# A change to a kernel

A Trainium2 kernel in raw Bass. Each change is traced through the code before it is run; then its result is given, and at the end why.

## The inputs

From the reference program:

~~~python
kernel_name = 'mk_early_fusion_embed_d1_tok_img256_r4_84b7fb'
~~~

The reference program's inputs, by name, type and shape:

~~~text
x: float32 [64, 3, 96, 96]
x_txt: int32 [64, 77]
L0_tok_W: float32 [64, 768]
L0_tok_b: float32 [64]
L0_txt_emb: float32 [64, 128]
L0_txt_W_upd: float32 [128, 128]
L0_txt_b_upd: float32 [128]
L0_txt_W_f: float32 [128, 128]
L0_txt_b_f: float32 [128]
L0_txt_decay_param: float32 [1]
L0_txt_norm_g: float32 [128]
L0_txt_norm_b: float32 [128]
L0_txt_cms_ln_g: float32 [4, 128]
L0_txt_cms_ln_b: float32 [4, 128]
L0_txt_cms_W1: float32 [4, 128, 512]
L0_txt_cms_b1: float32 [4, 512]
L0_txt_cms_W2: float32 [4, 512, 128]
L0_txt_cms_b2: float32 [4, 128]
L0_txt_head_W: float32 [128, 64]
L0_txt_head_b: float32 [64]
L0_attn_fw_W_in: float32 [64, 256]
L0_attn_fw_conv_w: float32 [128, 4]
L0_attn_fw_conv_b: float32 [128]
L0_attn_fw_W_x: float32 [128, 48]
L0_attn_fw_W_dt: float32 [16, 128]
L0_attn_fw_b_dt: float32 [128]
L0_attn_fw_A_log: float32 [128, 16]
L0_attn_fw_D: float32 [128]
L0_attn_fw_W_out: float32 [128, 64]
L0_attn_bw_W_in: float32 [64, 256]
L0_attn_bw_conv_w: float32 [128, 4]
L0_attn_bw_conv_b: float32 [128]
L0_attn_bw_W_x: float32 [128, 48]
L0_attn_bw_W_dt: float32 [16, 128]
L0_attn_bw_b_dt: float32 [128]
L0_attn_bw_A_log: float32 [128, 16]
L0_attn_bw_D: float32 [128]
L0_attn_bw_W_out: float32 [128, 64]
L0_attn_merge_W: float32 [128, 64]
L0_ffn_Wq_pk: float32 [64, 512]
L0_ffn_pk_keys: float32 [2, 64, 8, 32]
L0_ffn_Wq: float32 [64, 512]
L0_ffn_keys_table: float32 [32768, 64]
L0_ffn_values_table: float32 [32768, 64]
L0_ffn_Wo: float32 [512, 64]
~~~

## The kernel

This version passes the check below. Parts that the changes do not touch are left out, as marked.

~~~python
from contextlib import ExitStack
import numpy as np
import concourse.bass as bass
from concourse import mybir
ALU = mybir.AluOpType
ACT = mybir.ActivationFunctionType
AX = mybir.AxisListType
F32 = mybir.dt.float32
BF16 = mybir.dt.bfloat16
I32 = mybir.dt.int32
U32 = mybir.dt.uint32
B = 64
NI, NT = 36, 77
T = NI + NT
KC = 6
E = 64
# ... lines 17 to 19 left out
FC = 4
NS = 16
# ... lines 22 to 24 left out
H = 8
NK = 64
TOP = 16
KV = 2 * E
CA, CB = 4 * TOP, 12 * 4
CAND = CA + CB
LOWEST = -3.0e38
# ... lines 32 to 40 stand in the diff
LOG_MAX = 87.0
COLS = ['b_upd', 'b_f', 'norm_g', 'norm_b', 'decay', 'eps', 'iota']
WIDE = [('ident', DM), ('mean128', DM), ('w_upd', DM), ('w_f', DM),
        ('w1', LAYERS * FC * DM), ('w2', LAYERS * FC * DM), ('head_w', E), ('tok_w', KC * E),
# ... lines 45 to 51 stand in the diff
    at, out = 0, {}
    for name, n in parts:
        out[name] = (at, n)
        at += n
    return out, at
WIDE_AT, WIDE_N = offsets(WIDE)
SLIM_AT, SLIM_N = offsets(SLIM)
class Signal:
    def __init__(self, sem, steps):
        self.sem, self.steps, self.next = sem, steps, 0
    def at(self, b, step):
        return self.sem, b * len(self.steps) + self.steps.index(step) + 1
    def of(self, step):
        assert self.steps[self.next] == step, (self.steps[self.next], step)
        self.next = (self.next + 1) % len(self.steps)
        return self.sem, 1
class LoopTurn:
# ... lines 69 to 75 stand in the diff
def each(*names):
    return [f"{n}{i}" for i in range(LAYERS) for n in names]
def fused_embed_kernel(nc, x, tokens, wide_d, slim_d, table, out):
    with ExitStack() as ctx:
        def sb(name, shape, dt=F32):
            return ctx.enter_context(nc.sbuf_tensor(name, shape, dt))
        def bank(name):
            return ctx.enter_context(nc.psum_tensor(name, [128, 512], F32))
        def signal(name, steps):
            return Signal(ctx.enter_context(nc.semaphore(name)), steps)
        def sem(name):
            return ctx.enter_context(nc.semaphore(name))
        wide = sb("wide", [128, WIDE_N])
        slim = sb("slim", [64, SLIM_N])
        def W(name):
            a, n = WIDE_AT[name]
            return wide[:, a:a + n]
# ... lines 93 to 95 left out
        def col(name, i=0):
            a, _ = WIDE_AT[name]
            return wide[:, a + i:a + i + 1]
        def scol(name):
            a, _ = SLIM_AT[name]
            return slim[:, a:a + 1]
        ident = W('ident')
# ... lines 103 to 109 left out
        merge = S('merge').rearrange("p (r n) -> p r n", r=2)
# ... lines 111 to 113 left out
        wo = W('wo').rearrange("p (h n) -> p h n", h=H)
# ... lines 115 to 134 left out
        decay_e = sb("decay_e", [128, 3])
        hT = sb("hT", [64, T])
        nT = sb("nT", [64, 2, T])
        xpad = sb("xpad", [128, 2, TAPS - 1 + T])
        pre = sb("pre", [128, 4, T])
        gate = sb("gate", [128, 4, T])
        act = sb("act", [128, 4, T])
        xbc = sb("xbc", [128, 2, T])
# ... lines 143 to 156 stand in the diff
        sims = sb("sims", [T, 2 * H, NK])
        left = sb("left", [T, 2 * H, NK])
        topv = sb("topv", [T, 2, H, TOP])
        topi = sb("topi", [T, 2, H, TOP], U32)
        spare = state[:, :, :, :].rearrange("p r n t -> p (r n t)")
        cand = spare[0:T, 0:H * CAND].rearrange("t (h c) -> t h c", h=H)
        cleft = left[:, :, :].rearrange("t g k -> t (g k)")[:, 0:H * CAND].rearrange("t (h c) -> t h c", h=H)
        best = sb("best", [T, H, TOP])
        pos = sb("pos", [T, H, TOP], U32)
        hi_a = sb("hi_a", [T, H * TOP], U32)
# ... lines 167 to 191 stand in the diff
        mix_bank, wide_bank = bank("mix_bank"), bank("wide_bank")
# ... lines 193 to 207 stand in the diff
        out_sent = [sem(f"out_sent{p}") for p in range(2)]
        setup_v = sem("setup_v")
        setup_a = sem("setup_a")
        text_v = signal("text_v", ["tokens", "onehot", "mask", "keep", "mem_in", "mems", "x", "center", "scaled", "x_n"]
                        + each("center", "scaled", "h", "x"))
        text_a = signal("text_a", ["embed", "square", "log", "rstd"] + each("square", "log", "rstd", "gelu"))
# ... lines 214 to 223 left out
        mix_a = signal("mix_a", ["stream", "square", "log", "rstd", "pad", "z", "gate_e", "gate_l", "gate", "dt_low", "dt_pre", "abs",
                                 "exp", "dt_log"]
                       + [f"decay_{d}{g}" for d in "fb" for g in range(NS // NG)]
                       + ["o", "square2", "log2", "rstd2"])
        mix_p = signal("mix_p", ["mean", "var", "xz", "dt_low", "dt_pre"]
# ... lines 229 to 236 stand in the diff
                                 "wsum", "wrec", "wts", "rows", "spread"])
        sum_p = signal("sum_p", [f"c{c}" for c in range(len(CHUNKS))])
        sum_a = signal("sum_a", ["low", "high"])
        att_p = signal("att_p", ["sim", "vw", "turn", "out"])
        att_v = signal("att_v", ["masked", "max", "less", "sum", "rec", "probs"])
        att_a = signal("att_a", ["exp", "vw", "turn", "out"])
        block = ctx.enter_context(nc.Block())
        def turn(stages, n, i):
# ... lines 245 to 247 left out
            last, this, after, next2 = ((b - 1, 1 - p, i - 1 + p), (b, p, i), (b + 1, 1 - p, i + p), (b + 2, p, i + 1))
# ... lines 249 to 271 left out
        def first(b, n=1):
            return isinstance(b, int) and b < n
        @block.sync
        def _(sp):
            sp.dma_start(wide[:, :], wide_d).then_inc(weights_in, 16)
            sp.dma_start(slim[:, :], slim_d).then_inc(weights_in, 16)
            token_rows = tokens.rearrange("(b o) t -> b o t", o=1)
            def load(b, p):
                sp.dma_start(xin[:, p, :, :], x[b]).then_inc(x_in[p], 16)
# ... lines 281 to 286 stand in the diff
                    sp.wait_ge(*text_p.at(i * 2 + p, "stream"))
# ... lines 288 to 302 stand in the diff
            gather(1, 1)
            with g.Fori(1, B // 2) as i:
                gather(i * 2, 0)
                gather(i * 2 + 1, 1)
# ... lines 307 to 312 stand in the diff
            v.wait_ge(setup_a, 1)
            v.tensor_scalar(decay_e[:, 1:2], decay_e[:, 0:1], 1.0, None, ALU.add).then_inc(setup_v, 1)
            v.wait_ge(setup_v, 2)
            v.reciprocal(decay_e[:, 2:3], decay_e[:, 1:2]).then_inc(setup_v, 1)
            v.wait_ge(setup_v, 3)
            v.tensor_scalar(decay_e[:, 0:1], decay_e[:, 2:3], -1.0, None, ALU.add).then_inc(setup_v, 1)
            v.tensor_scalar(a_neg[:, :], a_neg[:, :], -1.0, None, ALU.mult).then_inc(setup_v, 1)
            v.wait_ge(setup_v, 5)
            decay_less = decay_e[:, 0:1]
            def text(b, p, k):
# ... lines 323 to 327 left out
                v.tensor_scalar(onehot[:, :], tok_f[0:64, :], col('iota')[0:64], None,
                                ALU.is_equal).then_inc(*text_v.of("onehot"))
                v.tensor_scalar(mask[:, :], tok_f[:, :], 0.0, None, ALU.not_equal).then_inc(*text_v.of("mask"))
                v.wait_ge(*text_v.at(b, "mask"))
                v.tensor_scalar(keep[:, :], mask[:, :], decay_less, 1.0, ALU.mult, ALU.add).then_inc(*text_v.of("keep"))
                yield
                v.wait_ge(*text_p.at(b, "u"))
                v.scalar_tensor_tensor(out=mem_in[:, :], in0=text_bank[:, 128:128 + NT], scalar=col('b_upd'),
                                       in1=mask[:, :], op0=ALU.add, op1=ALU.mult).then_inc(*text_v.of("mem_in"))
                v.wait_ge(*text_v.at(b, "mem_in"))
                v.tensor_tensor_scan(mems[:, :], keep[:, :], mem_in[:, :], 0.0, ALU.mult,
                                     ALU.add).then_inc(*text_v.of("mems"))
                yield
                v.wait_ge(*text_p.at(b, "f"))
                v.scalar_tensor_tensor(out=xt[:, :], in0=text_bank[:, 256:256 + NT], scalar=col('b_f'), in1=xe[:, :],
                                       op0=ALU.add, op1=ALU.add).then_inc(*text_v.of("x"))
                yield
                v.wait_ge(*text_p.at(b, "mean"))
                v.tensor_tensor(cen[:, :], xt[:, :], text_bank[:, 0:NT], ALU.subtract).then_inc(*text_v.of("center"))
                yield
                v.wait_ge(*text_a.at(b, "rstd"))
                v.tensor_tensor(hn[:, :], cen[:, :], rstd[:, :], ALU.mult).then_inc(*text_v.of("scaled"))
# ... lines 350 to 368 left out
            def mix(b, p, k):
# ... lines 370 to 410 left out
                v.tensor_tensor(dtx[:, :, :], dt[:, :, :], act[:, 0:2, :], ALU.mult).then_inc(*mix_v.of("dtx"))
# ... lines 412 to 437 left out
                for r, d in enumerate("fb"):
                    v.wait_ge(*mix_v.at(b, "scan_b3"))
                    for g in range(NS // NG):
# ... lines 441 to 443 left out
                        v.tensor_tensor(hg, hg, cb, ALU.mult).then_inc(*mix_v.of(f"c_{d}{g}"))
# ... lines 445 to 451 left out
                v.tensor_tensor(yv[:, :, :], yv[:, :, :], act[:, 2:4, :], ALU.mult).then_inc(*mix_v.of("y"))
# ... lines 453 to 456 left out
                v.tensor_tensor(h2T[:, p, :], hT[:, :], mix_bank[0:64, 256:256 + T], ALU.add).then_inc(*mix_v.of("h2"))
                yield
                v.wait_ge(*mix_p.at(b, "mean2"))
                v.tensor_tensor(mcen[:, :], h2T[:, p, :], mix_bank[0:64, 0:T],
                                ALU.subtract).then_inc(*mix_v.of("center2"))
                yield
                v.wait_ge(*mix_a.at(b, "rstd2"))
                v.tensor_tensor(n2T[:, :], mcen[:, :], mrstd[:, :], ALU.mult).then_inc(*mix_v.of("n2"))
                yield
                yield
            def keys(b, p, k):
                groups = [(q, h) for q in range(2) for h in range(H)]
                v.wait_ge(*key_a.at(b, "sims"))
                v.nop(nofuse=True)
                for q, h in groups:
                    ins = v.max(topv[:, q, h, 0:8], sims[:, q * H + h, :])
                ins.then_inc(*key_v.of("top8"))
# ... lines 474 to 479 stand in the diff
                yield
                v.wait_ge(*key_v.at(b, "left"))
                v.nop(nofuse=True)
                for q, h in groups:
                    ins = v.max(topv[:, q, h, 8:16], left[:, q * H + h, :])
# ... lines 485 to 493 left out
                ins.then_inc(*key_v.of("index"))
                yield
                v.wait_ge(*key_v.at(b, "index"))
                v.tensor_copy(topf[:, :, :, :], topi[:, :, :, :]).then_inc(*key_v.of("index_f"))
                v.tensor_tensor(cand[:, :, 0:CA].rearrange("t h (i j) -> t h i j", i=4),
                                topv[:, 0, :, 0:4].unsqueeze(3).to_broadcast([T, H, 4, TOP]),
                                topv[:, 1, :, :].unsqueeze(2).to_broadcast([T, H, 4, TOP]),
                                ALU.add).then_inc(*key_v.of("cand_a"))
                v.tensor_tensor(cand[:, :, CA:CAND].rearrange("t h (i j) -> t h i j", i=12),
# ... lines 503 to 508 stand in the diff
                for h in range(H):
                    ins = v.max(best[:, h, 0:8], cand[:, h, :])
                ins.then_inc(*key_v.of("best8"))
# ... lines 512 to 525 left out
                v.tensor_tensor(wraw[:, :, :], best[:, :, :], best[:, :, 0:1].to_broadcast([T, H, TOP]),
                                ALU.subtract).then_inc(*key_v.of("wraw"))
# ... lines 528 to 538 left out
                v.tensor_scalar(late[:, :], pf, float(CA), None, ALU.is_ge).then_inc(*key_v.of("bits"))
# ... lines 540 to 544 left out
                v.tensor_tensor(fb[:, 1, :], lo_b[:, :], lo_a[:, :], ALU.subtract).then_inc(*key_v.of("bits_f"))
                v.wait_ge(*key_v.at(b, "bits_f"))
                v.tensor_tensor(fb[:, :, :], fb[:, :, :], late[:, :].unsqueeze(1).to_broadcast([T, 2, H * TOP]),
                                ALU.mult).then_inc(*key_v.of("ranks_a"))
                v.wait_ge(*key_v.at(b, "ranks_a"))
# ... lines 550 to 564 stand in the diff
                    yield
                v.wait_ge(*key_v.at(b, "found1"))
# ... lines 567 to 580 stand in the diff
                    v.wait_ge(gathered[len(CHUNKS) - 1], (b - 1) * 16 * CHUNKS[-1])
                v.tensor_copy(rows[:, p, :], mix_bank[:, 0:T]).then_inc(*key_v.of("rows"))
                v.wait_ge(*key_p.at(b, "wts_turn"))
                if not first(b, 2):
                    v.wait_ge(*sum_p.at(b - 2, f"c{len(CHUNKS) - 1}"))
# ... lines 586 to 591 stand in the diff
            def sums_high(b, p, k):
                return idle(2 * (len(CHUNKS) - SPLIT))
            def attend(b, p, k):
                yield
# ... lines 596 to 602 left out
                v.tensor_reduce(rmax[:, :], att[:, :, :], AX.X, ALU.max).then_inc(*att_v.of("max"))
                v.wait_ge(*att_v.at(b, "max"))
                v.tensor_tensor(att[:, :, :], att[:, :, :], rmax[:, :].unsqueeze(2).to_broadcast([T, H, T]),
                                ALU.subtract).then_inc(*att_v.of("less"))
                yield
                v.wait_ge(*att_a.at(b, "exp"))
                v.tensor_reduce(rsum[:, :], att[:, :, :], AX.X, ALU.add).then_inc(*att_v.of("sum"))
                v.wait_ge(*att_v.at(b, "sum"))
                v.reciprocal(rrec[:, :], rsum[:, :]).then_inc(*att_v.of("rec"))
                v.wait_ge(*att_v.at(b, "rec"))
                v.tensor_tensor(att[:, :, :], att[:, :, :], rrec[:, :].unsqueeze(2).to_broadcast([T, H, T]),
                                ALU.mult).then_inc(*att_v.of("probs"))
# ... lines 615 to 618 left out
        def _(a):
            a.wait_ge(weights_in, 32)
# ... lines 621 to 623 left out
            a.activation(a_neg[:, :], a_neg[:, :], ACT.Exp).then_inc(setup_a, 1)
# ... lines 625 to 640 left out
            def text(b, p, k):
# ... lines 642 to 649 left out
                for i in range(LAYERS):
# ... lines 651 to 653 left out
                    for c in range(FC):
                        ins = a.activation(hid[:, c, :], hidden_bank[:, c * NT:(c + 1) * NT], ACT.Gelu,
                                           bias=col('b1', i * FC + c))
# ... lines 657 to 660 left out
            def mix(b, p, k):
                a.wait_ge(*text_p.at(b, "stream"))
                a.activation(hT[:, 0:NI], hidden_bank[0:64, 384:384 + NI], ACT.Identity, bias=scol('tok_b'))
                a.activation(hT[:, NI:T], hidden_bank[0:64, 384 + NI:384 + T], ACT.Identity,
                             bias=scol('head_b')).then_inc(*mix_a.of("stream"))
# ... lines 666 to 670 left out
                a.activation(xpad[:, :, TAPS - 1:], xz[:, 0:2, :], ACT.Copy).then_inc(*mix_a.of("pad"))
                a.activation(pre[:, 2:4, :], xz[:, 2:4, :], ACT.Copy).then_inc(*mix_a.of("z"))
                yield
                a.wait_ge(*mix_a.at(b, "z"))
                a.wait_ge(*mix_v.at(b, "conv3"))
                a.activation(gate[:, :, :], pre[:, :, :], ACT.Exp, scale=-1.0).then_inc(*mix_a.of("gate_e"))
                a.wait_ge(*mix_a.at(b, "gate_e"))
                a.activation(gate[:, :, :], gate[:, :, :], ACT.Ln, bias=1.0).then_inc(*mix_a.of("gate_l"))
                a.wait_ge(*mix_a.at(b, "gate_l"))
                a.activation(gate[:, :, :], gate[:, :, :], ACT.Exp, scale=-1.0).then_inc(*mix_a.of("gate"))
                yield
                a.wait_ge(*mix_p.at(b, "dt_low"))
                a.activation(xbc[:, :, :], mix_bank[:, 0:2 * T].rearrange("p (r t) -> p r t", r=2),
                             ACT.Copy).then_inc(*mix_a.of("dt_low"))
                a.wait_ge(*mix_p.at(b, "dt_pre"))
                for r in range(2):
                    ins = a.activation(dtp[:, r, :], mix_bank[:, 256 + r * T:256 + (r + 1) * T], ACT.Identity,
# ... lines 688 to 696 stand in the diff
                for q in range(2 * NS // NG):
                    r, g = q // (NS // NG), q % (NS // NG)
                    if q == 0:
                        a.wait_ge(*mix_v.at(b, "zeros"))
                    if q >= 2:
                        a.wait_ge(*mix_v.at(b, f"zero_{'fb'[(q - 2) // (NS // NG)]}{(q - 2) % (NS // NG)}"))
# ... lines 703 to 705 left out
                    ins.then_inc(*mix_a.of(f"decay_{'fb'[r]}{g}"))
# ... lines 707 to 712 left out
                a.activation(oT[:, 1, ::-1], mix_bank[0:64, T:2 * T], ACT.Copy).then_inc(*mix_a.of("o"))
# ... lines 714 to 717 left out
                a.wait_ge(*key_p.at(b, "q"))
                a.activation(qp[:, :, :], wide_bank[:, 0:4 * T].rearrange("p (c t) -> p c t", c=4),
                             ACT.Copy).then_inc(*key_a.of("q"))
                yield
                a.wait_ge(*key_p.at(b, "sims"))
                if not first(b):
                    a.wait_ge(*key_v.at(b - 1, "index"))
# ... lines 725 to 727 left out
                ins.then_inc(*key_a.of("sims"))
                a.wait_ge(*key_p.at(b, "heads"))
                if not first(b, 2):
                    a.wait_ge(*att_p.at(b - 2, "sim"))
                for c in range(2):
                    ins = a.activation(qT[:, p, 4 * c:4 * c + 4, :],
                                       (mix_bank, wide_bank)[c][0:64, 0:4 * T].rearrange("d (h t) -> d h t", h=4),
                                       ACT.Copy, scale=float(E) ** -0.5)
# ... lines 736 to 747 stand in the diff
                    if c in (HALF - 1, len(CHUNKS) - 1):
                        half = c // HALF
                        t0, t1 = half * BANK_TOKENS, min(T, (half + 1) * BANK_TOKENS)
# ... lines 751 to 759 stand in the diff
            def sums_high(b, p, k):
                return copy_sums(b, range(SPLIT, len(CHUNKS)))
            def attend(b, p, k):
                yield
                a.wait_ge(*att_v.at(b, "less"))
                a.activation(att[:, :, :], att[:, :, :], ACT.Exp).then_inc(*att_a.of("exp"))
                a.wait_ge(*att_p.at(b, "vw"))
                a.activation(vw[:, :, :], head_bank[0][0:T, :].rearrange("t (h e) -> t h e", h=H),
                             ACT.Copy).then_inc(*att_a.of("vw"))
# ... lines 769 to 778 left out
                a.activation(res[:, p, :], head_bank[0][0:T, 0:E], ACT.Copy).then_inc(*att_a.of("out"))
# ... lines 780 to 786 left out
        def _(t):
            t.wait_ge(weights_in, 32)
            def mm(o, lhsT, rhs, start=True, stop=True):
                return t.matmul(o, lhsT, rhs, start=start, stop=stop)
            def text(b, p, k):
                t.wait_ge(*text_v.at(b, "onehot"))
                mm(text_bank[:, 0:NT], S('emb'), onehot[:, :]).then_inc(*text_p.of("embed"))
                t.wait_ge(*text_a.at(b, "embed"))
                mm(text_bank[:, 128:128 + NT], W('w_upd'), xe[:, :]).then_inc(*text_p.of("u"))
                yield
                t.wait_ge(*text_v.at(b, "mems"))
                mm(text_bank[:, 256:256 + NT], W('w_f'), mems[:, :]).then_inc(*text_p.of("f"))
# ... lines 799 to 802 left out
                def var(i):
                    t.wait_ge(*text_v.at(b, f"center{i}"))
                    t.wait_ge(*text_a.at(b, f"square{i}"))
                    mm(text_bank[:, 128:128 + NT], W('mean128'), sq[:, :]).then_inc(*text_p.of(f"var{i}"))
# ... lines 807 to 812 left out
                for i in range(LAYERS):
# ... lines 814 to 816 left out
                    if i == 0 and not first(b):
                        t.wait_ge(*mix_a.at(b - 1, "stream"))
# ... lines 819 to 833 left out
                mm(hidden_bank[0:64, 384 + NI:384 + T], W('head_w'), xt[:, :]).then_inc(*text_p.of("stream"))
                yield
            def mix(b, p, k):
                def mean(i, x_ap, ready):
                    t.wait_ge(*ready)
                    t.nop(nofuse=True)
                    mm(mix_bank[0:64, 0:T], S('mean64'), x_ap).then_inc(*mix_p.of(f"mean{i}"))
                def var(i):
                    t.wait_ge(*mix_v.at(b, f"center{i}"))
                    t.wait_ge(*mix_a.at(b, f"square{i}"))
# ... lines 844 to 850 stand in the diff
                yield
                t.wait_ge(*mix_v.at(b, "n_bwd"))
                for z in range(2):
# ... lines 854 to 863 left out
                t.wait_ge(*mix_a.at(b, "dt_low"))
# ... lines 865 to 882 left out
                if not first(b):
                    t.wait_ge(*key_a.at(b - 1, "sims"))
# ... lines 885 to 894 left out
                def sum_states(r):
                    for n in range(NS):
                        if n % NG == 0:
                            t.wait_ge(*mix_v.at(b, f"c_{'fb'[r]}{n // NG}"))
# ... lines 899 to 912 left out
                t.wait_ge(*mix_a.at(b, "o"))
# ... lines 914 to 925 left out
                ins.then_inc(*key_p.of("q"))
                yield
                t.wait_ge(*key_a.at(b, "q"))
                for c in range(4):
                    o = 256 * (c % 2)
                    ins = mm(row_bank[c // 2][0:T, o:o + 256], qp[:, c, :], pk_keys[:, c, :])
                ins.then_inc(*key_p.of("sims"))
                for h in range(H):
                    o = (h % 4) * T
                    ins = mm((mix_bank, wide_bank)[h // 4][0:64, o:o + T], wq[:, h, :], n2T[:, :])
# ... lines 936 to 951 stand in the diff
                    if c == 0:
# ... lines 953 to 966 stand in the diff
            def sums_low(b, p, k):
                return add_rows(b, p, range(SPLIT))
            def sums_high(b, p, k):
                return add_rows(b, p, range(SPLIT, len(CHUNKS)))
            def attend(b, p, k):
                t.wait_ge(*sum_a.at(b, "high"))
# ... lines 973 to 982 left out
                ins.then_inc(*att_p.of("vw"))
                yield
                t.wait_ge(*att_v.at(b, "probs"))
                t.wait_ge(*att_a.at(b, "vw"))
# ... lines 987 to 996 left out
                mm(head_bank[0][0:T, 0:E], h2T[:, p, :], ident[0:64, 0:64], False, True).then_inc(*att_p.of("out"))
                yield
            schedule(t, text, mix, keys, sums_low, sums_high, attend)
def kernel(**inputs):
# ... lines 1001 to 1010 left out
    blocks = np.zeros((4, 32, 4, 4, NK), np.float32)
    for c in range(4):
        for j in range(4):
            blocks[j, :, c, j, :] = pk[c // 2, :, (c % 2) * 4 + j, :].T
# ... lines 1015 to 1020 stand in the diff
    own_row = np.tile(np.eye(2 * NS, dtype=np.float32), (4, 1))
    own_row[0:32] = 0.0
    wide = {
        'ident': np.eye(128, dtype=np.float32), 'mean128': np.full((128, 128), 1.0 / 128, np.float32),
# ... lines 1025 to 1031 left out
        'conv_w': both('conv_w').transpose(1, 0, 2).reshape(128, -1),
        'conv_b': both('conv_b').T, 'b_dt': both('b_dt').T,
        'a_log': both('A_log').transpose(1, 0, 2).reshape(128, -1), 'skip_d': both('D').T,
        'pk_keys': blocks.reshape(128, -1), 'causal': causal,
# ... lines 1036 to 1042 stand in the diff
    }
    w_dt = np.zeros((64, 2 * DM), np.float32)
    w_dt[0:RK] = both('W_dt').transpose(1, 0, 2).reshape(RK, -1)
    slim = {
        'emb': txt('emb'), 'mean64': np.full((64, 64), 1.0 / 64, np.float32),
# ... lines 1048 to 1067 left out
~~~

## The check

Each version is built for the chip and then run in the instruction-level simulator with its race detector on. The run must end, and the outputs must be finite and agree with the reference within bounds. A version can fail by a data race, a semaphore race, a deadlock, NaN or inf, wrong values, a read of memory that it has not written, or a refusal by the build. The simulator fills memory that was never written with NaN and refuses most reads of bytes that still belong to an earlier tile.

## Change 1, to the kernel above

~~~diff
--- before.py
+++ after.py
@@ -32,9 +32,14 @@
 EPS = 1e-5
 PAIRS = H * TOP
 BANK_TOKENS = 512 // H
-CHUNKS = [16] * 4 + [13, 12, 12, 12]
+RH = H - 1
+GP = RH * TOP
+LEND = 8
+NB = NK * NK // 128
+TILES = [t for t in range(T) if t % LEND != LEND - 1]
+CHUNKS = [14] * 4 + [11, 11, 11, 10]
 STARTS = [sum(CHUNKS[:c]) for c in range(len(CHUNKS))]
-HALF = STARTS.index(BANK_TOKENS)
+HALF = STARTS.index(TILES.index(BANK_TOKENS))
 BUSY_TOKENS = 16
 SPLIT = 6
 LOG_EXP = "natural_log_exp_and_others"
@@ -45,7 +50,7 @@
         ('ln_g', LAYERS), ('ln_b', LAYERS), ('b1', LAYERS * FC), ('b2', LAYERS),
         ('w_x', 2 * 128), ('w_out', 2 * E), ('conv_w', 2 * TAPS), ('conv_b', 2), ('b_dt', 2),
         ('a_log', 2 * NS), ('skip_d', 2), ('pk_keys', 4 * 4 * NK), ('causal', T), ('iota16', TOP),
-        ('head_base', PAIRS), ('own_head', H), ('own_row', 2 * NS), ('wo', H * E)] + [(c, 1) for c in COLS]
+        ('iota64', NK), ('lend', T + LEND - 1), ('head_base', GP), ('own_head', H), ('own_row', 2 * NS), ('wo', H * E)] + [(c, 1) for c in COLS]
 SLIM = [('emb', DM), ('mean64', E), ('w_in', 2 * 2 * DM), ('w_dt', 2 * DM), ('merge', 2 * E),
         ('wq_pk', 4 * DM), ('wq', H * E), ('tok_b', 1), ('head_b', 1)]
 def offsets(parts):
@@ -69,7 +74,7 @@
     def __init__(self, value, parity):
         self.value, self.parity = value, parity
 TURN = """T M T M T T M M H T H T M T M H H M T M A M T A T A M A M M M T T M M L L T K K L K K K K L T L K K
-          L K L L K L K T L K T L K K T L K"""
+          L K L L K L K T L K T L K K T L K K K"""
 def idle(steps):
     for _ in range(steps):
         yield
@@ -143,14 +148,12 @@
         bc_parts = sb("bc_parts", [128, 2, T], BF16)
         own_row = sb("own_row", [128, 2 * NS], BF16)
         dtp = sb("dtp", [128, 2, T])
-        dte = sb("dte", [128, 2, T])
         dtl = sb("dtl", [128, 2, T])
         dt = sb("dt", [128, 2, T])
         dtx = sb("dtx", [128, 2, T])
         a_neg = sb("a_neg", [128, 2 * NS])
         state = sb("state", [128, 2, NS, T])
-        yv = sb("yv", [128, 2, T])
-        oT = sb("oT", [64, 2, T])
+        yv, oT = dtx, nT
         h2T = sb("h2T", [64, 2, T])
         n2T = sb("n2T", [64, T])
         qp = sb("qp", [128, 4, T])
@@ -167,25 +170,41 @@
         lo_a = sb("lo_a", [T, H * TOP], U32)
         hi_b = sb("hi_b", [T, H * TOP], U32)
         lo_b = sb("lo_b", [T, H * TOP], U32)
-        ranks = sb("ranks", [T, 2, H * TOP])
-        fb = sb("fb", [T, 2, H * TOP])
+        key_work = sb("key_work", [T, 4, PAIRS])
+        ranks, fb = key_work[:, 0:2, :], key_work[:, 2:4, :]
         late = sb("late", [T, H * TOP])
-        hit = spare[0:T, H * CAND:H * CAND + H * TOP * TOP].rearrange("t (c r) -> t c r", r=TOP)
-        found = sb("found", [T, 2, H * TOP])
-        flat = sb("flat", [T, H * TOP])
+        hits = spare[0:T, H * CAND:H * CAND + H * TOP * TOP]
+        hit = hits[:, 0:GP * TOP].rearrange("t (c r) -> t c r", r=TOP)
+        same_rank = hits[:, 0:TOP * TOP].rearrange("t (a s) -> t a s", s=TOP)
+        same_key = hits.rearrange("t (q k r) -> t q k r", q=2, r=TOP)
+        found = sb("found", [T, 2, GP])
+        flat = sb("flat", [T, GP])
+        vals = sb("vals", [T, 2, PAIRS])
         rows = sb("rows", [PAIRS, 2, T], I32)
         wraw = sb("wraw", [T, H, TOP])
         wexp = sb("wexp", [T, H, TOP])
         wsum = sb("wsum", [T, H])
         wrec = sb("wrec", [T, H])
-        wts = sb("wts", [T, PAIRS])
         spread = sb("spread", [PAIRS, 2, T, H])
         qT = sb("qT", [64, 2, H, T])
-        G = sb("G", [PAIRS, T, KV])
+        top_less = sb("top_less", [T, 2])
+        e01 = sb("e01", [T, 2, NK])
+        e_rest = sb("e_rest", [T, 2, NK // 2])
+        e_parts = sb("e_parts", [T, 2, 4, NK // 2], BF16)
+        e1n = sb("e1n", [T, 2, NK])
+        counts = sb("counts", [T, 2, NK])
+        ident_bf = sb("ident_bf", [128, 128], BF16)
+        pick_key = sb("pick_key", [128, NB, 128], BF16)
+        partsT = sb("partsT", [128, 2, T], BF16)
+        countsT = sb("countsT", [128, T], BF16)
+        e1T = sb("e1T", [128, T])
+        dense_w = sb("dense_w", [128, NB, T])
+        dense_tab = sb("dense_tab", [128, NB, KV])
+        G = sb("G", [PAIRS, len(TILES), KV])
         kvT = sb("kvT", [KV, H, T])
-        vw = sb("vw", [T, H, E])
-        att = sb("att", [T, H, T])
-        attT = sb("attT", [T, H, T])
+        vw = key_work[:, :, :].rearrange("t a b -> t (a b)").rearrange("t (h e) -> t h e", h=H)
+        att = sims[:, :, :].rearrange("t g k -> t (g k)")[:, 0:H * T].rearrange("t (h j) -> t h j", h=H)
+        attT = left[:, :, :].rearrange("t g k -> t (g k)")[:, 0:H * T].rearrange("t (h j) -> t h j", h=H)
         rsum = sb("rsum", [T, H])
         res = sb("res", [T, 2, E])
         text_bank, hidden_bank = bank("text_bank"), bank("hidden_bank")
@@ -193,15 +212,20 @@
         row_bank = [bank(f"row_bank{i}") for i in range(2)]
         head_bank = [bank(f"head_bank{i}") for i in range(2)]
         decay_bank = [mix_bank, wide_bank]
+        dense_banks = [(row_bank[0], row_bank[1]), (mix_bank, wide_bank)]
         def decay_of(g):
             return decay_bank[g % 2][:, 0:NG * T].rearrange("p (n t) -> p n t", n=NG)
         def decay_cols(g):
             return decay_of(g)[:, :, 0:1]
+        rank_w = row_bank[1][0:T, 2 * PAIRS:2 * PAIRS + 2 * TOP].rearrange("t (q r) -> t q r", q=2)
+        dense_sum = head_bank[1][:, 392:392 + T]
         rmax = head_bank[1][0:T, 496:496 + H]
         rrec = head_bank[1][0:T, 504:504 + H]
         fa = row_bank[0][0:T, 0:2 * PAIRS].rearrange("t (q c) -> t q c", q=2)
         topf = row_bank[1][0:T, 0:2 * PAIRS].rearrange("t (q h s) -> t q h s", q=2, h=H)
         weights_in = sem("weights_in")
+        dense_in = sem("dense_in")
+        setup_g = sem("setup_g")
         x_in = [sem(f"x_in{p}") for p in range(2)]
         tok_in = [sem(f"tok_in{p}") for p in range(2)]
         gathered = [sem(f"gathered{c}") for c in range(len(CHUNKS))]
@@ -229,8 +253,13 @@
                        + ["b_f0", "b_f1", "b_f2", "b_f3", "b_b0", "b_b1", "b_b2", "b_b3"]
                        + ["c_f0", "c_f1", "c_f2", "c_f3", "c_b0", "c_b1", "c_b2", "c_b3"]
                        + ["y", "o", "merged", "mean2", "var2"])
-        key_p = signal("key_p", ["q", "sims", "heads", "rows_turn", "wts_turn"])
-        key_a = signal("key_a", ["q", "sims", "heads", "wexp"])
+        key_p = signal("key_p", ["q", "sims", "heads", "lend", "rows_turn", "wts_turn"])
+        key_a = signal("key_a", ["q", "sims", "heads", "wexp", "lend"])
+        den_v = signal("den_v", ["top_less", "hi", "rest", "mid", "last", "lo", "e1n", "same_rank", "count", "same_key",
+                                 "ranked", "counts", "e1T"]
+                       + [f"{s}{u}" for u in range(NB // 4) for s in ("e1_", "w")])
+        den_a = signal("den_a", ["e01", "partsT", "countsT"])
+        den_p = signal("den_p", ["partsT", "countsT"] + [f"pair{u}" for u in range(NB // 4)] + ["sum"])
         key_v = signal("key_v", ["top8", "left", "top16", "index", "index_f", "cand_a", "cand_b", "best8", "cleft",
                                  "best16", "wraw", "pos", "bits", "bits_f", "ranks_a", "ranks_b", "hit0", "pick0", "found0",
                                  "hit1", "pick1", "found1", "flat", "rows_f",
@@ -281,6 +310,9 @@
                 sp.dma_start(tok_i[:, p, :], token_rows[b].to_broadcast([128, NT])).then_inc(tok_in[p], 16)
             load(0, 0)
             load(1, 1)
+            own_rows = table[RH * NK * NK:H * NK * NK, :].rearrange("(j m i) d -> i j m d", i=2, m=NB)
+            for i in range(2):
+                sp.dma_start(dense_tab[i * NK:(i + 1) * NK, :, :], own_rows[i]).then_inc(dense_in, 16)
             with sp.Fori(0, B // 2 - 1) as i:
                 for p in range(2):
                     sp.wait_ge(*text_v.at(i * 2 + p, "tokens"))
@@ -288,15 +320,22 @@
                     load(i * 2 + 2 + p, p)
         @block.gpsimd
         def _(g):
+            g.wait_ge(weights_in, 32)
+            g.tensor_copy(ident_bf[:, :], ident)
+            g.tensor_copy(pick_key[0:NK, :, :].rearrange("p m (i j) -> p (m i) j", i=2),
+                          ident[0:NK, 0:NK].unsqueeze(2).to_broadcast([NK, NK, NK]))
+            g.tensor_copy(pick_key[NK:128, :, :].rearrange("p m (i j) -> p (m i) j", i=2),
+                          ident[NK:128, NK:128].unsqueeze(1).to_broadcast([NK, NK, NK])).then_inc(setup_g, 1)
             def gather(b, p):
                 g.wait_ge(*key_v.at(b, "rows"))
                 for c, n in enumerate(CHUNKS):
                     if not first(b):
                         g.wait_ge(*sum_p.at(b - 1, f"c{c}"))
                     g.nop(nofuse=True)
-                    for t in range(STARTS[c], STARTS[c] + n):
+                    for j in range(STARTS[c], STARTS[c] + n):
+                        t = TILES[j]
                         g.indirect_dma_start(
-                            out=G[:, t, :], out_offset=None, in_=table,
+                            out=G[:, j, :], out_offset=None, in_=table,
                             in_offset=bass.IndirectOffsetOnAxis(ap=rows[:, p, t:t + 1], axis=0)
                         ).then_inc(gathered[c], 16)
             gather(0, 0)
@@ -307,6 +346,7 @@
         @block.vector
         def _(v):
             v.memset(xpad[:, :, 0:TAPS - 1], 0.0)
+            v.memset(e_parts[:, :, 0:1, :], 0.0)
             v.wait_ge(weights_in, 32)
             v.tensor_scalar(a_neg[:, :], W('a_log'), LOG_MAX, None, ALU.min).then_inc(setup_v, 1)
             v.tensor_copy(own_row[:, :], W('own_row'))
@@ -474,6 +514,8 @@
                 yield
                 v.wait_ge(*key_v.at(b, "top8"))
                 v.nop(nofuse=True)
+                v.tensor_scalar(top_less[:, :], topv[:, :, RH, 0], -1.0, None,
+                                ALU.mult).then_inc(*den_v.of("top_less"))
                 for q, h in groups:
                     ins = v.match_replace(left[:, q * H + h, :], topv[:, q, h, 0:8], sims[:, q * H + h, :], LOWEST)
                 ins.then_inc(*key_v.of("left"))
@@ -503,6 +545,18 @@
                                 topv[:, 0, :, 4:16].unsqueeze(3).to_broadcast([T, H, 12, 4]),
                                 topv[:, 1, :, 0:4].unsqueeze(2).to_broadcast([T, H, 12, 4]),
                                 ALU.add).then_inc(*key_v.of("cand_b"))
+                e0 = e01[:, 0, :].rearrange("t (g k) -> t g k", g=2)
+                v.wait_ge(*den_a.at(b, "e01"))
+                v.tensor_copy(e_parts[:, :, 1, :], e0).then_inc(*den_v.of("hi"))
+                v.wait_ge(*den_v.at(b, "hi"))
+                v.tensor_tensor(e_rest[:, :, :], e0, e_parts[:, :, 1, :], ALU.subtract).then_inc(*den_v.of("rest"))
+                v.wait_ge(*den_v.at(b, "rest"))
+                v.tensor_copy(e_parts[:, :, 2, :], e_rest[:, :, :]).then_inc(*den_v.of("mid"))
+                v.wait_ge(*den_v.at(b, "mid"))
+                v.tensor_tensor(e_rest[:, :, :], e_rest[:, :, :], e_parts[:, :, 2, :],
+                                ALU.subtract).then_inc(*den_v.of("last"))
+                v.wait_ge(*den_v.at(b, "last"))
+                v.tensor_copy(e_parts[:, :, 3, :], e_rest[:, :, :]).then_inc(*den_v.of("lo"))
                 yield
                 v.wait_ge(*key_v.at(b, "cand_b"))
                 v.nop(nofuse=True)
@@ -550,15 +604,15 @@
                 v.tensor_tensor(fa[:, :, :], ranks[:, :, :], fb[:, :, :], ALU.add).then_inc(*key_v.of("ranks_b"))
                 yield
                 v.wait_ge(*key_v.at(b, "ranks_b"))
-                hit4 = hit[:, :, :].rearrange("t (h s) r -> t h s r", h=H)
+                hit4 = hit[:, :, :].rearrange("t (h s) r -> t h s r", h=RH)
                 for q in range(2):
                     if q == 1:
                         v.wait_ge(*key_v.at(b, "found0"))
-                    v.tensor_tensor(hit[:, :, :], fa[:, q, :].unsqueeze(2).to_broadcast([T, H * TOP, TOP]),
-                                    W('iota16')[0:T].unsqueeze(1).to_broadcast([T, H * TOP, TOP]),
+                    v.tensor_tensor(hit[:, :, :], fa[:, q, 0:GP].unsqueeze(2).to_broadcast([T, GP, TOP]),
+                                    W('iota16')[0:T].unsqueeze(1).to_broadcast([T, GP, TOP]),
                                     ALU.is_equal).then_inc(*key_v.of(f"hit{q}"))
                     v.wait_ge(*key_v.at(b, f"hit{q}"))
-                    v.tensor_tensor(hit4, hit4, topf[:, q, :, :].unsqueeze(2).to_broadcast([T, H, TOP, TOP]),
+                    v.tensor_tensor(hit4, hit4, topf[:, q, 0:RH, :].unsqueeze(2).to_broadcast([T, RH, TOP, TOP]),
                                     ALU.mult).then_inc(*key_v.of(f"pick{q}"))
                     v.wait_ge(*key_v.at(b, f"pick{q}"))
                     v.tensor_reduce(found[:, q, :], hit[:, :, :], AX.X, ALU.add).then_inc(*key_v.of(f"found{q}"))
@@ -567,14 +621,33 @@
                 v.scalar_tensor_tensor(out=flat[:, :], in0=found[:, 1, :], scalar=float(NK), in1=found[:, 0, :],
                                        op0=ALU.mult, op1=ALU.add).then_inc(*key_v.of("flat"))
                 v.wait_ge(*key_v.at(b, "flat"))
-                v.tensor_tensor(found[:, 0, :], flat[:, :], W('head_base')[0:T], ALU.add).then_inc(*key_v.of("rows_f"))
+                v.tensor_tensor(vals[:, 0, 0:GP], flat[:, :], W('head_base')[0:T], ALU.add).then_inc(*key_v.of("rows_f"))
                 v.wait_ge(*key_a.at(b, "wexp"))
                 v.tensor_reduce(wsum[:, :], wexp[:, :, :], AX.X, ALU.add).then_inc(*key_v.of("wsum"))
                 v.wait_ge(*key_v.at(b, "wsum"))
                 v.reciprocal(wrec[:, :], wsum[:, :]).then_inc(*key_v.of("wrec"))
                 v.wait_ge(*key_v.at(b, "wrec"))
-                v.tensor_tensor(wts[:, :].rearrange("t (h s) -> t h s", h=H), wexp[:, :, :],
-                                wrec[:, :].unsqueeze(2).to_broadcast([T, H, TOP]), ALU.mult).then_inc(*key_v.of("wts"))
+                v.tensor_tensor(vals[:, 1, 0:GP].rearrange("t (h s) -> t h s", h=RH), wexp[:, 0:RH, :],
+                                wrec[:, 0:RH].unsqueeze(2).to_broadcast([T, RH, TOP]),
+                                ALU.mult).then_inc(*key_v.of("wts"))
+                v.tensor_scalar(e1n[:, :, :], e01[:, 1:2, :].to_broadcast([T, 2, NK]), wrec[:, RH:H], None,
+                                ALU.mult).then_inc(*den_v.of("e1n"))
+                yield
+                v.tensor_tensor(same_rank, fa[:, 0, GP:PAIRS].unsqueeze(1).to_broadcast([T, TOP, TOP]),
+                                W('iota16')[0:T].unsqueeze(2).to_broadcast([T, TOP, TOP]),
+                                ALU.is_equal).then_inc(*den_v.of("same_rank"))
+                v.tensor_scalar(rank_w[:, 1, :], W('iota16')[0:T], -1.0, float(TOP), ALU.mult, ALU.add)
+                v.wait_ge(*den_v.at(b, "same_rank"))
+                v.tensor_reduce(rank_w[:, 0, :], same_rank, AX.X, ALU.add).then_inc(*den_v.of("count"))
+                v.wait_ge(*den_v.at(b, "count"))
+                v.tensor_tensor(same_key, topf[:, :, RH, :].unsqueeze(2).to_broadcast([T, 2, NK, TOP]),
+                                W('iota64')[0:T].unsqueeze(1).unsqueeze(3).to_broadcast([T, 2, NK, TOP]),
+                                ALU.is_equal).then_inc(*den_v.of("same_key"))
+                v.wait_ge(*den_v.at(b, "same_key"))
+                v.tensor_tensor(same_key, same_key, rank_w.unsqueeze(2).to_broadcast([T, 2, NK, TOP]),
+                                ALU.mult).then_inc(*den_v.of("ranked"))
+                v.wait_ge(*den_v.at(b, "ranked"))
+                v.tensor_reduce(counts[:, :, :], same_key, AX.X, ALU.add).then_inc(*den_v.of("counts"))
                 yield
                 v.wait_ge(*key_p.at(b, "rows_turn"))
                 if not first(b, 2):
@@ -586,6 +659,21 @@
                 v.tensor_tensor(spread[:, p, :, :], wide_bank[:, 0:T].unsqueeze(2).to_broadcast([PAIRS, T, H]),
                                 W('own_head').unsqueeze(1).to_broadcast([PAIRS, T, H]),
                                 ALU.mult).then_inc(*key_v.of("spread"))
+                v.tensor_copy(e1T[:, :], wide_bank[:, 128:128 + T]).then_inc(*den_v.of("e1T"))
+                yield
+                v.wait_ge(*den_v.at(b, "e1T"))
+                if not first(b):
+                    v.wait_ge(*den_p.at(b - 1, "sum"))
+                for u in range(NB // 4):
+                    kept, e0s = dense_banks[u % 2]
+                    part = dense_w[:, 4 * u:4 * u + 4, :]
+                    v.wait_ge(*den_p.at(b, f"pair{u}"))
+                    v.scalar_tensor_tensor(out=part, in0=kept[:, 0:4 * T].rearrange("p (n t) -> p n t", n=4),
+                                           scalar=float(TOP), in1=e1T[:, :].unsqueeze(1).to_broadcast([128, 4, T]),
+                                           op0=ALU.is_gt, op1=ALU.mult).then_inc(*den_v.of(f"e1_{u}"))
+                    v.wait_ge(*den_v.at(b, f"e1_{u}"))
+                    v.tensor_tensor(part, part, e0s[:, 0:4 * T].rearrange("p (n t) -> p n t", n=4),
+                                    ALU.mult).then_inc(*den_v.of(f"w{u}"))
                 yield
             def sums_low(b, p, k):
                 return idle(2 * SPLIT)
@@ -688,9 +776,9 @@
                                        bias=col('b_dt', r))
                 ins.then_inc(*mix_a.of("dt_pre"))
                 a.wait_ge(*mix_a.at(b, "dt_pre"))
-                a.activation(dte[:, :, :], dtp[:, :, :], ACT.Abs).then_inc(*mix_a.of("abs"))
+                a.activation(dtl[:, :, :], dtp[:, :, :], ACT.Abs).then_inc(*mix_a.of("abs"))
                 a.wait_ge(*mix_a.at(b, "abs"))
-                a.activation(dtl[:, :, :], dte[:, :, :], ACT.Exp, scale=-1.0).then_inc(*mix_a.of("exp"))
+                a.activation(dtl[:, :, :], dtl[:, :, :], ACT.Exp, scale=-1.0).then_inc(*mix_a.of("exp"))
                 a.wait_ge(*mix_a.at(b, "exp"))
                 a.activation(dtl[:, :, :], dtl[:, :, :], ACT.Ln, bias=1.0).then_inc(*mix_a.of("dt_log"))
                 yield
@@ -736,12 +824,29 @@
                 ins.then_inc(*key_a.of("heads"))
                 yield
             def keys(b, p, k):
-                for _ in range(9):
-                    yield
+                yield
+                yield
+                a.wait_ge(*den_v.at(b, "top_less"))
+                for q in range(2):
+                    ins = a.activation(e01[:, q, :], sims[:, q * H + RH, :], ACT.Exp, bias=top_less[:, q:q + 1])
+                ins.then_inc(*den_a.of("e01"))
+                for _ in range(7):
+                    yield
+                a.wait_ge(*den_p.at(b, "partsT"))
+                a.activation(partsT[:, :, :], mix_bank[:, 0:2 * T].rearrange("p (g t) -> p g t", g=2),
+                             ACT.Copy).then_inc(*den_a.of("partsT"))
                 a.wait_ge(*key_v.at(b, "wraw"))
                 a.activation(wexp[:, :, :], wraw[:, :, :], ACT.Exp).then_inc(*key_a.of("wexp"))
-                for _ in range(6):
-                    yield
+                for _ in range(5):
+                    yield
+                a.wait_ge(*key_p.at(b, "lend"))
+                a.activation(vals[:, :, GP:PAIRS], wide_bank[0:T, 0:2 * TOP].rearrange("t (v s) -> t v s", v=2),
+                             ACT.Copy).then_inc(*key_a.of("lend"))
+                yield
+                a.wait_ge(*den_p.at(b, "countsT"))
+                a.activation(countsT[:, :], row_bank[0][:, 0:T], ACT.Copy).then_inc(*den_a.of("countsT"))
+                yield
+                yield
             def copy_sums(b, chunks):
                 for c in chunks:
                     yield
@@ -751,9 +856,15 @@
                         a.wait_ge(*sum_p.at(b, f"c{c}"))
                         if half == 0 and not first(b):
                             a.wait_ge(*att_p.at(b - 1, "vw"))
-                        a.activation(kvT[:, :, t0:t1],
-                                     head_bank[half][:, 0:(t1 - t0) * H].rearrange("p (t h) -> p h t", h=H),
-                                     ACT.Copy).then_inc(*sum_a.of(("low", "high")[half]))
+                        n = (t1 - t0) // LEND
+                        own = kvT[:, 0:RH, t0:t0 + n * LEND].rearrange("p h (k c) -> p h k c", c=LEND)
+                        sums = head_bank[half][:, 0:n * LEND * H].rearrange("p (k c h) -> p k c h", c=LEND, h=H)
+                        a.activation(own[:, :, :, 0:RH], sums[:, :, 0:RH, 0:RH].rearrange("p k c h -> p h k c"), ACT.Copy)
+                        ins = a.activation(own[:, :, :, RH], sums[:, :, 0:RH, RH].rearrange("p k c -> p c k"), ACT.Copy)
+                        if half == 1:
+                            a.activation(kvT[:, 0:RH, T - 1], head_bank[1][:, n * LEND * H:n * LEND * H + RH], ACT.Copy)
+                            ins = a.activation(kvT[:, RH, :], dense_sum, ACT.Copy)
+                        ins.then_inc(*sum_a.of(("low", "high")[half]))
                     yield
             def sums_low(b, p, k):
                 return copy_sums(b, range(SPLIT))
@@ -844,7 +955,7 @@
                     t.nop(nofuse=True)
                     mm(mix_bank[0:64, 128:128 + T], S('mean64'), msq[:, :]).then_inc(*mix_p.of(f"var{i}"))
                 if not first(b):
-                    t.wait_ge(*key_v.at(b - 1, "spread"))
+                    t.wait_ge(*den_v.at(b - 1, f"w{NB // 4 - 1}"))
                 mean("", hT[:, :], mix_a.at(b, "stream"))
                 yield
                 var("")
@@ -936,16 +1047,56 @@
                 ins.then_inc(*key_p.of("heads"))
                 yield
             def keys(b, p, k):
-                for _ in range(13):
-                    yield
-                t.wait_ge(*key_v.at(b, "rows_f"))
+                for _ in range(8):
+                    yield
+                if first(b):
+                    t.wait_ge(setup_g, 1)
                 t.wait_ge(*key_a.at(b, "heads"))
+                t.wait_ge(*den_v.at(b, "lo"))
                 t.nop(nofuse=True)
-                t.transpose(mix_bank[:, 0:T], found[:, 0, :], ident[0:T, 0:T]).then_inc(*key_p.of("rows_turn"))
+                for g in range(2):
+                    ins = mm(mix_bank[:, g * T:(g + 1) * T], e_parts[:, g, :, :].rearrange("t c k -> t (c k)"),
+                             ident_bf[0:T, 0:T])
+                ins.then_inc(*den_p.of("partsT"))
+                for _ in range(6):
+                    yield
                 t.wait_ge(*key_v.at(b, "wts"))
                 t.nop(nofuse=True)
-                t.transpose(wide_bank[:, 0:T], wts[:, :], ident[0:T, 0:T]).then_inc(*key_p.of("wts_turn"))
-                yield
+                for c in range(RH):
+                    o = LEND - 1 - c
+                    ins = mm(wide_bank[0:T, 0:2 * TOP].rearrange("t (v s) -> t v s", v=2), W('lend')[0:T, o:o + T],
+                             vals[:, :, c * TOP:(c + 1) * TOP], c == 0, c == RH - 1)
+                ins.then_inc(*key_p.of("lend"))
+                t.wait_ge(*key_a.at(b, "lend"))
+                t.wait_ge(*den_a.at(b, "partsT"))
+                t.nop(nofuse=True)
+                t.transpose(mix_bank[:, 0:T], vals[:, 0, :], ident[0:T, 0:T]).then_inc(*key_p.of("rows_turn"))
+                t.transpose(wide_bank[:, 0:T], vals[:, 1, :], ident[0:T, 0:T])
+                t.wait_ge(*den_v.at(b, "e1n"))
+                t.nop(nofuse=True)
+                t.transpose(wide_bank[:, 128:128 + T], e1n[:, :, :].rearrange("t i j -> t (i j)"),
+                            ident[0:T, 0:T]).then_inc(*key_p.of("wts_turn"))
+                yield
+                t.wait_ge(*den_v.at(b, "counts"))
+                t.nop(nofuse=True)
+                t.transpose(row_bank[0][:, 0:T], counts[:, :, :].rearrange("t q k -> t (q k)"),
+                            ident[0:T, 0:T]).then_inc(*den_p.of("countsT"))
+                yield
+                t.wait_ge(*den_a.at(b, "countsT"))
+                for u in range(NB // 4):
+                    if u == 1:
+                        t.wait_ge(*den_v.at(b, "e1T"))
+                    if u >= 2:
+                        t.wait_ge(*den_v.at(b, f"w{u - 2}"))
+                    t.nop(nofuse=True)
+                    kept, e0s = dense_banks[u % 2]
+                    for n in range(4):
+                        m = 4 * u + n
+                        i = 2 * m % (NK // 2)
+                        mm(kept[:, n * T:(n + 1) * T], pick_key[:, m, :], countsT[:, :])
+                        ins = mm(e0s[:, n * T:(n + 1) * T], own_row[:, i:i + 2].unsqueeze(2).to_broadcast([128, 2, NK]),
+                                 partsT[:, 2 * m // (NK // 2), :])
+                    ins.then_inc(*den_p.of(f"pair{u}"))
                 yield
             def add_rows(b, p, chunks):
                 for c in chunks:
@@ -953,14 +1104,22 @@
                         t.wait_ge(*key_v.at(b, "spread"))
                         if not first(b):
                             t.wait_ge(*att_a.at(b - 1, "out"))
+                        else:
+                            t.wait_ge(dense_in, 32)
+                        t.wait_ge(*den_v.at(b, f"w{NB // 4 - 1}"))
+                        t.nop(nofuse=True)
+                        for m in range(NB):
+                            ins = mm(dense_sum, dense_tab[:, m, :], dense_w[:, m, :], m == 0, m == NB - 1)
+                        ins.then_inc(*den_p.of("sum"))
                     t.wait_ge(gathered[c], (b + 1) * 16 * CHUNKS[c])
                     t.nop(nofuse=True)
-                    for j in range(STARTS[c], STARTS[c] + CHUNKS[c]):
-                        if j == STARTS[c] + CHUNKS[c] // 2:
+                    for g in range(STARTS[c], STARTS[c] + CHUNKS[c]):
+                        if g == STARTS[c] + CHUNKS[c] // 2:
                             yield
+                        j = TILES[g]
                         o = j % BANK_TOKENS * H
                         n = min(BUSY_TOKENS, BANK_TOKENS - j % BANK_TOKENS, T - j)
-                        ins = mm(head_bank[j // BANK_TOKENS][:, o:o + n * H], G[:, j, :],
+                        ins = mm(head_bank[j // BANK_TOKENS][:, o:o + n * H], G[:, g, :],
                                  spread[:, p, j:j + n, :].rearrange("p t h -> p (t h)"))
                     ins.then_inc(*sum_p.of(f"c{c}"))
                     yield
@@ -1015,6 +1174,9 @@
     tri = np.where(np.tril(np.ones((T, T), bool)), 0.0, LOWEST).astype(np.float32)
     causal = np.zeros((128, T), np.float32)
     causal[0:T] = tri
+    lend = np.zeros((128, T + LEND - 1), np.float32)
+    for t in range(LEND - 1, T, LEND):
+        lend[t, t] = 1.0
     w_x = np.zeros((2, DM, 128), np.float32)
     w_x[:, :, 0:RK] = both('W_x')[:, :, 0:RK]
     w_x[:, :, 32:128] = np.tile(both('W_x')[:, :, RK:], (1, 1, 3))
@@ -1036,7 +1198,8 @@
         'iota16': np.broadcast_to(np.arange(TOP, dtype=np.float32), (128, TOP)),
         'own_row': own_row, 'own_head': np.repeat(np.eye(H, dtype=np.float32), TOP, axis=0),
         'wo': np.tile(a['L0_ffn_Wo'].reshape(H, 64, 64).transpose(1, 0, 2).reshape(64, -1), (2, 1)),
-        'head_base': np.broadcast_to(np.repeat(np.arange(H, dtype=np.float32) * NK * NK, TOP), (128, H * TOP)),
+        'iota64': np.broadcast_to(np.arange(NK, dtype=np.float32), (128, NK)), 'lend': lend,
+        'head_base': np.broadcast_to(np.repeat(np.arange(RH, dtype=np.float32) * NK * NK, TOP), (128, GP)),
         'b_upd': txt('b_upd')[:, None], 'b_f': txt('b_f')[:, None], 'norm_g': txt('norm_g')[:, None],
         'norm_b': txt('norm_b')[:, None], 'decay': np.broadcast_to(txt('decay_param'), (128, 1)),
         'eps': np.full((128, 1), EPS, np.float32), 'iota': np.arange(128, dtype=np.float32)[:, None],
~~~

### Trace

1. Hunks in order.
 - Constants: RH=7, GP=112, LEND=8, NB=32, TILES, CHUNKS, HALF.
 - WIDE gains iota64 and lend, and head_base shrinks. TURN gains two K.
 - SBUF: dte removed; yv=dtx, oT=nT; ranks/fb/vw share key_work; att on sims, attT on left; dense buffers added; G shortened.
 - PSUM views: rank_w in row_bank[1], dense_sum in head_bank[1], dense_banks.
 - Signals: dense_in, setup_g, den_v, den_a, den_p; "lend" in key_p and key_a.
 - sync loads dense_tab; gpsimd builds ident_bf and pick_key and gathers TILES only.
 - vector, scalar and tensor `keys`, `copy_sums`, `add_rows`, the mix start wait, and the host tables.

2. Counts. T=113, and the tokens with t%8==7 are 7..111, 14 of them, so TILES has 99. CHUNKS sums to 56+43=99. TILES.index(64)=56=STARTS[4], so HALF=4; chunks 3 and 7 trigger half 0 and half 1. A gather chunk raises 16 per tile and PE waits `(b + 1) * 16 * CHUNKS[c]`; consistent.

3. Do the generators match TURN? K in the new TURN: 8 on the first line, 9 on the second, 17. PE yields 8+6+1+1+1=17. Scalar yields 2+7+5+1+1+1=17. Vector gains two over the old schedule, whose PE count was 13+2=15 and scalar 9+6=15. All meet at 17 if the vector's partly hidden body had 15.

4. Can the new waits cycle? The last K steps, index 13 on. Vector 13: wts, e1n. PE 14: waits wts, emits "lend", waits key_a "lend". Scalar 14: waits key_p "lend". Vector 14: counts; vector 15 waits rows_turn from PE 14. PE 15 waits counts; scalar 15 waits countsT. PE 16 emits pair0, then waits e1T (vector 15) for u=1 and w0 for u=2; vector 16 consumes the pairs in order. Earlier, PE 8 waits "lo", scalar 9 waits partsT. No cycle. Vector 16 of batch b waits `den_p.at(b - 1, "sum")`; the first L stands before the first K of a turn. The mapping of letters to batches is left out; with L serving the batch of the previous turn, den_p order is pair7(b-1), sum(b-1), partsT(b), as its list demands.

5. Signal orders. den_v program order: top_less, hi, rest, mid, last, lo, e1n, same_rank, count, same_key, ranked, counts, e1T, then e1_0, w0, ... e1_7, w7; the list comprehension gives that. den_a and den_p agree likewise. Each has one producing engine, so no wait mixes sources. The two dense_in DMAs are awaited only at their total, 32, as the Trainium skill asks in its DMA page (only full counts mean that data landed).

6. Are the lent slots right? `lend[t, t]=1` for t=7..111. With o=7-c, output row t' receives row t'+7-c, nonzero only at t'=8k+c. So tile 8k+c carries, in pairs 112..127, head c of token 8k+7. Start is on c=0, and the seven matmuls write one region. Row 112 gets zeros: row 0, weight 0, a valid index. The copy takes `sums[:, :, 0:RH, RH]` as "p c k" into `own[:, :, :, RH]`, head c of token 8k+7. Half 1 has n=6; token 112 is copied from columns 384..390. Skipped tokens hold spill from an earlier tile's wide write, and only their unread columns. Every read column t was last written by tile t.

7. Is the dense head right? flat = 64*key1 + key0; own_rows splits it as j=key1, 2m+i=key0. own_row columns 2m%32 and the next, over parts 1..3, sum hi+mid+lo of key0; its zero rows meet the memset part 0. pick_key adds counts of key0=2m+i and key1=j. counts are n0(a) and 16-s; `is_gt 16` means n0(a)>s, the staircase of chosen pairs. A key outside the top contributes 0, and neither term alone exceeds 16. Weights exp(s0-max0)·exp(s1-max1)·wrec equal the softmax. Integers up to 32 are exact in bf16. Only an exact boundary tie would differ.

8. PSUM overlap: dense_sum is 392..504, rmax 496..503, rrec 504..511. A conflict? PE writes dense_sum(b) after `att_a.at(b - 1, "out")`, past the last use of rmax and rrec. For attend(b), PE first waits `sum_a "high"`, raised after the scalar copy of dense_sum; lines 596-602, where the vector starts, are left out, but they mask attention scores that PE makes after that wait. Token sums reach only 49*8=392. The 32 accumulating matmuls are consecutive, and later start matmuls in that bank clear bits, not data (the Trainium skill, PSUM page). Disjoint in time.

9. Other banks. partsT in mix_bank waits key_a "heads"; rows_turn overwrites it after den_a "partsT". Pair 0 takes both row banks after counts (topf, fa, rank_w read) and countsT. Pair 1 takes mix and wide after e1T, which follows rows and spread on the vector. Next mix waits w7. No shared bank is left open. Each vector instruction has at most one PSUM tensor input.

10. att on sims: sims(b) is written on scalar in the last of 15 M steps, after the turn's four A. Scalar has by then waited att_p "turn" and "out". The new scalar reader e01 is awaited by vector before any later masked write. attT on left: vector rewrites left only after key_a "sims", which scalar raises after its "out" wait. vw on key_work follows the same chain. These close.

11. yv=dtx: all b-products are consumed before `scan_b3`, which is awaited before the c loop; the yv lines 445-451 are left out but sit after it. oT=nT: the scalar copy follows the PE output, later than PE's reading of nT; the next nT write follows the merged result that h2 uses. dtl in place has its waits: "abs" then "exp".

12. spare: 8*112+2048=2944 of 3616 floats. same_rank overwrites hit after found1 was awaited; same_key after count. rank_w[:, 1] has no increment of its own, but two later awaited vector operations stand between it and "ranked". state is rewritten after vector finished counts, on which scalar's countsT wait depends.

13. First reads: e_parts part 0 by memset, pick_key and ident_bf before setup_g. The increment sits on the third Pool copy; each core runs its instructions in order and completion needs all eight, so it covers the first two. dense_tab is covered by dense_in.

14. Reuse: vals, e1n, counts, partsT, countsT and e_parts are rewritten only after a PE event later than their read. dense_w waits "sum". dtypes pair bf16 with bf16 in each new matmul.

15. Space: added about 44.4 KB (dense_tab 16384, dense_w 14464, pick_key 8192, the rest small), freed about 19.9 KB, net about 24.5 KB per partition. The full total cannot be formed, since allocations are left out; the visible large ones suggest room under 208 KiB.

16. No fault follows from the printed lines. The riskiest new access is dense_sum over rmax, closed by `t.wait_ge(*att_a.at(b - 1, "out"))`. What remains is the hidden space total and hidden schedule mapping. The forecast is a pass.

Verdict before the run: it passes the check (chance of passing: 77 in 100).

### Result

The version was refused by the build.

~~~text
AssertionError: matmul: the stationary operand (lhsT) lowers to [[32, 128], [1, 2], [0, 64]], which must be a [K, M] pattern with exactly one free dimension (got 3 dims including the partition dim); slice or rearrange lhsT so its free dims merge (the compiler back end: "RHS AP can only have one free dimension")
  line 295, in schedule: turn(stages, n, n // 2)
  line 290, in turn: next(running[name])
  line 1097, in keys: ins = mm(e0s[:, n * T:(n + 1) * T], own_row[:, i:i + 2].unsqueeze(2).to_broadcast([128, 2, NK]),
  line 901, in mm: return t.matmul(o, lhsT, rhs, start=start, stop=stop)
~~~

## Trying a fix

The message comes from `t.matmul`, reached through `mm` on line 1097. The stationary operand lowers to [[32, 128], [1, 2], [0, 64]]: 128 partitions of the 32-column `own_row`, then two adjacent columns, each repeated `NK` = 64 times. A step of 1 over 2 and a step of 0 over 64 cannot merge, so two free dimensions remain where one is allowed. The change's `own_row[:, i:i + 2].unsqueeze(2).to_broadcast([128, 2, NK])` sets this off. A repair must send column i to output partitions 0..63 and column i+1 to 64..127, with one free dimension in the stationary operand. Two 64-column matmuls do so without new memory; a materialized table would add 4096 bytes per partition. The other new stationary operands are contiguous or merge, as `(c k)`, `(i j)` and `(q k)` do.

~~~diff
--- before.py
+++ after.py
@@ -1095,6 +1095,8 @@
                         i = 2 * m % (NK // 2)
                         mm(kept[:, n * T:(n + 1) * T], pick_key[:, m, :], countsT[:, :])
-                        ins = mm(e0s[:, n * T:(n + 1) * T], own_row[:, i:i + 2].unsqueeze(2).to_broadcast([128, 2, NK]),
-                                 partsT[:, 2 * m // (NK // 2), :])
+                        for r in range(2):
+                            ins = mm(e0s[r * NK:(r + 1) * NK, n * T:(n + 1) * T],
+                                     own_row[:, i + r:i + r + 1].to_broadcast([128, NK]),
+                                     partsT[:, 2 * m // (NK // 2), :])
                     ins.then_inc(*den_p.of(f"pair{u}"))
                 yield
~~~

Each stationary operand becomes [[32, 128], [0, 64]], with one free dimension, and the two outputs cover all 128 partitions in separate quadrants. The second matmul carries the increment, so each pair stays fully counted, and no memory is added. The new risk is a refusal of the zero step or of an output starting at partition 64. The build stopped while tensor code was being written, so a later refusal, race or value fault may still be hidden. Chance of passing: 70 in 100.

The patched version failed with a data race.

~~~text
RaceCondition: Serialization hazard (Pool instruction with Q7 core 4 reading SBUF partitions 64-79 then Pool instruction with Q7 core 0 reading SBUF partitions 64-79): the earlier instruction is Pool instruction #5 and engine Pool is only synchronized with Pool instructions through #4 when the current instruction issues; two Q7 cores both reading, or both writing, the same 16 SBUF partitions at the same time can corrupt data and hang the Pool engine (seen on trn2 hardware). Make the Pool engine wait for the earlier instruction's completion before it issues the current one.
Earlier instruction:
I-118 :  PL TensorCopy wait:S[weights_in]>=32 out=[dt.bfloat16@ident_bf_set:[[128, 128], [1, 128]]] in=[dt.float32@wide_set:[[7522, 128], [1, 128]]] 
Current instruction:
[cut]
~~~

### A second try, on top of the first

The first fault is gone: the build finished and the simulator ran, showing a hazard that it hid. The earlier instruction copies `ident` into `ident_bf` over 128 partitions, so core 4 reads partitions 64-79. The message cuts the current one; core 0 on those partitions matches the third copy, whose operands begin at partition `NK` = 64, since cores are counted from the start partition. Trace step 13 used in-order cores, which says nothing between cores 4 and 0. The second copy begins at partition 0, so its cores keep their own partitions. The change's three copies have no wait between them. A repair can make Pool wait for the first copy before issuing the third. Counting all three copies on `setup_g` supplies that, and the tensor wait must then ask for 3.

~~~diff
--- before.py
+++ after.py
@@ -322,7 +322,8 @@
         def _(g):
             g.wait_ge(weights_in, 32)
-            g.tensor_copy(ident_bf[:, :], ident)
+            g.tensor_copy(ident_bf[:, :], ident).then_inc(setup_g, 1)
             g.tensor_copy(pick_key[0:NK, :, :].rearrange("p m (i j) -> p (m i) j", i=2),
-                          ident[0:NK, 0:NK].unsqueeze(2).to_broadcast([NK, NK, NK]))
+                          ident[0:NK, 0:NK].unsqueeze(2).to_broadcast([NK, NK, NK])).then_inc(setup_g, 1)
+            g.wait_ge(setup_g, 2)
             g.tensor_copy(pick_key[NK:128, :, :].rearrange("p m (i j) -> p (m i) j", i=2),
                           ident[NK:128, NK:128].unsqueeze(1).to_broadcast([NK, NK, NK])).then_inc(setup_g, 1)
@@ -1051,5 +1052,5 @@
                     yield
                 if first(b):
-                    t.wait_ge(setup_g, 1)
+                    t.wait_ge(setup_g, 3)
                 t.wait_ge(*key_a.at(b, "heads"))
                 t.wait_ge(*den_v.at(b, "lo"))
~~~

Pool now holds the third copy until both earlier ones have completed, so core 0 cannot meet core 4 on partitions 64-79. The third increment is ordered after the wait for 2, and the tensor engine reads both tables only at 3. The first gather follows `rows`, which depends on that tensor wait. The reported race came early in the run, so a later race in the shared buffers or a wrong value may still show; that is the main doubt. Chance of passing: 71 in 100.

The patched version passed the check.

The build refusal and the data race are gone, and the run ends with agreeing outputs; it was not run on a chip. The patch cures both faults. It gives up one 128-column operand for two 64-column matmuls, 64 in place of 32 per batch. Waiting for 2 on `setup_g` is more order than needed: the first copy alone had to finish. "The second matmul carries the increment" is true only at `n` = 3; one increment serves eight such matmuls. The first try's hunk was run alone; the second try's hunks were run only together and on top of it.

## Why change 1 failed

Two rules decide the case. The first is the builder's: outside `perf_mode=DoubleRow`, a stationary operand has one free dimension after merging, and two dimensions that each count more than 1 merge only if the outer step equals inner step times inner count, here 0 × 64 = 0 against 1.

The second is for Pool: compute cores are counted from the operand's start partition, and two cores both reading, or both writing, the same 16 partitions at once are a real hazard on trn2. A core may start the next instruction while others still work on the last. The printed Pool block before the change issued only gathers, so it had no pair of compute copies to order.

The trace in hindsight. Step 7 judged the `own_row` view only by the values it selects and did not ask whether its two free dimensions merge. A broadcast view with one free dimension may serve as stationary operand, as the patched version shows. Step 14 checked dtypes of the new matmuls, not access patterns. Its claim that each new matmul pairs bf16 with bf16 is also too broad: the `lend` and `dense_sum` matmuls pair fp32 with fp32, which did no harm here.

Step 13 asked only whether one increment covers three Pool copies. Order within a core answers that, but it does not order two cores that share partitions because the copies start at different ones. Step 16 then listed only the hidden space total and the hidden schedule mapping as open, and so left both faults out.

Step 15's figures hold: about 44.4 KB added, about 19.9 KB freed, about 24.5 KB net. They do not decide the case, and the patched version allocates nothing more.

To carry over. When a change feeds a matmul a sliced and broadcast view as lhsT, write its lowered [step, count] pairs and check that the free dimensions merge into one; a step-0 dimension inside a step-1 dimension does not merge.
